# A change to a kernel

A Trainium2 kernel in raw Bass for eight cores. Each change is traced through the code before it is run; then its result is given, and at the end why.

## The inputs

From the reference program:

~~~python
kernel_name = 'mk_seq_preln_d2_jaxref_r8_b1bc8b'
~~~

The reference program's inputs, by name, type and shape, before any split over the cores:

~~~text
L0_attn_x: float32 [8, 256, 128]
L0_attn_Wqkv: float32 [128, 384]
L0_attn_Wproj: float32 [128, 128]
L0_attn_cascade_w: float32 [15]
L0_ffn_w1_w: float32 [512, 128]
L0_ffn_w1_s: float32 [512]
L0_ffn_w2_w: float32 [512, 128]
L0_ffn_w2_s: float32 [512]
L0_ffn_h1_w: float32 [512, 512]
L0_ffn_h1_s: float32 [512]
L0_ffn_h2_w: float32 [512, 512]
L0_ffn_h2_s: float32 [512]
L0_ffn_w3_w: float32 [128, 512]
L0_ffn_w3_s: float32 [128]
L1_attn_W_q: float32 [128, 128]
L1_attn_W_k: float32 [128, 128]
L1_attn_W_v: float32 [128, 128]
L1_attn_W_o: float32 [128, 128]
L1_attn_R: float32 [8, 16]
L1_ffn_gate_w: float32 [128, 8]
L1_ffn_gate_b: float32 [8]
L1_ffn_w1: float32 [8, 128, 512]
L1_ffn_w3: float32 [8, 128, 512]
L1_ffn_w2: float32 [8, 512, 128]
~~~

## The kernel

This version passes the check below. Parts that the changes do not touch are left out, as marked.

~~~python
from contextlib import ExitStack
import numpy as np
import concourse.bass as bass
from concourse import mybir
ALU = mybir.AluOpType
ACT = mybir.ActivationFunctionType
F32 = mybir.dt.float32
BF16 = mybir.dt.bfloat16
I32 = mybir.dt.int32
AX = mybir.AxisListType
P = 128
NCORES, T, D = 8, 256, 128
TB = T // P
BANK = 512
H, HD = 16, 8
HID = 512
HT = HID // P
C, CP = 25, 32
TOP = 32
BITS = 16
ITERS = 10
HG = 4
NG = H // HG
# ... lines 24 to 31 left out
QK_AT = (CP, 2 * CP, 0, 0)
# ... lines 33 to 43 left out
class LayerNorm:
    def __init__(self, nc, r, turn, tp, idle, summed=None):
        self.nc, self.r, self.turn, self.tp, self.idle, self.summed = nc, r, turn, tp, idle, summed
        self.rows = [r.x[:, tb, :] if summed is None else summed[:, tb, 0:D] for tb in range(TB)]
    def vector(self, dve):
        nc, r, turn, sems = self.nc, self.r, self.turn, self.r.norm_sems
        twice, inverse, guess, deviation, root = (r.norm_small[:, i, :] for i in range(5))
        for tb in range(TB):
# ... lines 52 to 56 left out
        for tb in range(TB):
# ... lines 58 to 62 left out
        nc.vector.reciprocal(inverse, twice).then_inc(sems.inverted, 1)
        dve.wait_ge(sems.rooted, turn + 1)
        nc.vector.reciprocal(guess, deviation).then_inc(sems.guessed, 1)
        dve.wait_ge(sems.inverted, turn + 1)
        dve.wait_ge(sems.guessed, turn + 1)
        for tb in range(TB):
            nc.vector.tensor_scalar(root[:, tb:tb + 1], deviation[:, tb:tb + 1], inverse[:, tb:tb + 1], guess[:, tb:tb + 1],
                                    ALU.mult, ALU.add).then_inc(sems.refined, 1)
        for tb in range(TB):
# ... lines 72 to 80 left out
        for tb in range(TB):
            pe.wait_ge(sems.normed, TB * turn + tb + 1)
            nc.tensor.transpose(self.tp[:, tb, 0:P], r.xn[:, tb, :], r.ident[:]).then_inc(sems.turned, 1)
    def scalar(self, act):
# ... lines 85 to 88 left out
        nc.scalar.activation(r.norm_small[:, 3, :], r.norm_moments[:, :, 1], ACT.Sqrt, bias=r.eps[:, 0:1], scale=4.0).then_inc(sems.rooted, 1)
        nc.scalar.activation(r.norm_early[:, 1, :], r.eps[:], (ACT.Exp, ACT.Silu, ACT.Exp, ACT.Silu)[turn])
        if self.summed is not None:
            for tb in range(TB):
                act.wait_ge(sems.normed, TB * turn + tb + 1)
                nc.scalar.activation(r.x[:, tb, :], self.rows[tb], ACT.Copy)
        act.wait_ge(sems.turned, TB * turn + 1)
        nc.scalar.activation(r.xnT[:, 0:P], self.tp[:, 0, 0:P], ACT.Copy)
# ... lines 97 to 126 left out
def project_rotated(nc, r):
    with ExitStack() as ctx:
        def sem(name):
            return ctx.enter_context(nc.semaphore(f"p0_{name}"))
# ... lines 131 to 138 left out
        def _(pe):
# ... lines 140 to 144 left out
            for tb in range(TB):
                last = nc.tensor.matmul(pv[:, tb * D:(tb + 1) * D], r.xnT[:, tb * P:(tb + 1) * P], r.wqkv0[:, 2 * D:3 * D],
# ... lines 147 to 166 left out
        def _(act):
            act.wait_ge(values_ready, 1)
            nc.scalar.activation(r.v0[:].rearrange("p t d -> p (t d)"), pv[:, 0:TB * D], ACT.Copy)
def cascade_attention(nc, r, a):
    with ExitStack() as ctx:
        def sb(name, shape, dt=F32):
            return ctx.enter_context(nc.sbuf_tensor(f"ca_{name}", shape, dt))
        def sem(name):
            return ctx.enter_context(nc.semaphore(f"ca_{name}"))
# ... lines 176 to 187 left out
        attn = sb("attn", [P, TB, D])
        attnT = sb("attnT", [P, TB, P])
        ps = ctx.enter_context(nc.psum_tensor("ca_ps", [P, 2, BANK], F32))
        pb = ctx.enter_context(nc.psum_tensor("ca_pb", [P, BANK], F32))
        pt = ctx.enter_context(nc.psum_tensor("ca_pt", [P, 2, BANK], F32))
        po = ctx.enter_context(nc.psum_tensor("ca_po", [P, TB, H, HD], F32))
        pf = ctx.enter_context(nc.psum_tensor("ca_pf", [P, TB, BANK], F32))
        (scored, scores_copied, bias_ready, maxed, exped, inverted, mixed, turned, probT_copied, weighed,
         all_inverted, normed, attn_turned, attnT_copied) = (sem(n) for n in (
             "scored scores_copied bias_ready maxed exped inverted mixed turned probT_copied weighed "
             "all_inverted normed attn_turned attnT_copied").split())
        block = ctx.enter_context(nc.Block())
        norm = LayerNorm(nc, r, 1, pt, pb[:], pf)
        @block.sync
        def _(sp):
            load_rest(sp, r, a)
        @block.gpsimd
        def _(pool):
            mask_queries(nc, pool, r, EARLY, H)
# ... lines 207 to 213 stand in the diff
            pool.wait_ge(r.stacks_cleared, 3)
            nc.gpsimd.memset(r.v32[:, :, :, HD:HD + 1], 1.0)
            pool.wait_ge(r.ff_w_loaded, 16 * 10)
            nc.gpsimd.tensor_tensor(r.w3T[:], r.w3T[:], r.s3[:].unsqueeze(1).broadcast_to((P, HT, D)), ALU.mult)
        @block.tensor
        def _(pe):
            def score(h):
                pe.wait_ge(r.masked, h + 1)
                if h >= 2:
                    pe.wait_ge(scores_copied, h - 1)
                for tb in range(TB):
                    mine = slice(AT[tb].stop - P, AT[tb].stop)
                    nc.tensor.matmul(ps[:, h % 2, AT[tb]], r.queries[:, h, tb * P:(tb + 1) * P], r.kT[:, 0:KEYS[tb]],
                                     start=True, stop=False, skip_group_check=True)
                    last = nc.tensor.matmul(ps[:, h % 2, mine], r.ident_b[:], r.causal[:], start=False, stop=True,
                                            skip_group_check=True)
                last.then_inc(scored, 1)
            def bias(h):
                for n, tb in enumerate(ORDER):
                    pe.wait_ge(mixed, TB * (h - 1) + n + 1)
                    last = nc.tensor.matmul(pb[:, 0:KEYS[tb]], mix[:, (h - 1) % 2, tb:tb + 1].broadcast_to((P, P)),
                                            prob[:, (h - 1) % 2, AT[tb]], start=(n == 0), stop=(n == TB - 1),
                                            skip_group_check=True)
# ... lines 237 to 244 left out
            def weigh(h):
                pe.wait_ge(probT_copied, h + 1)
                own = slice(h * HD, (h + 1) * HD)
                nc.tensor.matmul(po[:, 0, h, :], probT[:, h % 2, 0:P], r.v0[:, 0, own], start=True, stop=True,
                                 skip_group_check=True)
                nc.tensor.matmul(po[:, 1, h, :], probT[:, h % 2, P:2 * P], r.v0[:, 0, own], start=True, stop=False,
                                 skip_group_check=True)
                nc.tensor.matmul(po[:, 1, h, :], probT[:, h % 2, 2 * P:3 * P], r.v0[:, 1, own], start=False, stop=True,
                                 skip_group_check=True).then_inc(weighed, 1)
# ... lines 254 to 270 left out
            for tb in range(TB):
                nc.tensor.matmul(pf[:, tb, 0:D], r.ident[:], r.x[:, tb, :], start=True, stop=False)
# ... lines 273 to 275 left out
            for tb in range(TB):
                pe.wait_ge(attnT_copied, tb + 1)
                nc.tensor.matmul(pf[:, tb, 0:D], attnT[:, tb, :], r.wo0[:], start=False, stop=True).then_inc(r.x_made, 1)
            norm.tensor(pe)
        @block.scalar
        def _(act):
            def copy_scores(h):
# ... lines 283 to 285 left out
                nc.scalar.activation(scores[:, h % 2, :], ps[:, h % 2, 0:P + T], ACT.Copy, scale=-1.0).then_inc(scores_copied, 1)
            def exps(h):
                for n, tb in enumerate(ORDER):
# ... lines 289 to 291 left out
                    nc.scalar.activation(prob[:, h % 2, AT[tb]], biased[:, h % 2, AT[tb]], ACT.Exp, scale=-1.0,
# ... lines 293 to 299 left out
            nc.scalar.activation(attnT[:, 0, :], pt[:, 0, 0:P], ACT.Copy).then_inc(attnT_copied, 1)
            norm.scalar(act)
        @block.vector
        def _(dve):
            def peak(h):
# ... lines 305 to 307 left out
                for tb in ORDER:
                    if h:
                        nc.vector.tensor_tensor_reduce(biased[:, h % 2, AT[tb]], scores[:, h % 2, AT[tb]], pb[:, 0:KEYS[tb]],
                                                       op0=ALU.add, op1=ALU.min, scale=1.0, scalar=2 * BIG,
# ... lines 312 to 315 left out
            def mixing(h):
                for n, tb in enumerate(ORDER):
                    dve.wait_ge(exped, TB * h + n + 1)
                    nc.vector.reciprocal(rden[:, h % 2, tb:tb + 1], den[:, tb, h:h + 1]).then_inc(inverted, 1)
                    dve.wait_ge(inverted, TB * h + n + 1)
# ... lines 321 to 335 left out
            nc.vector.reciprocal(rall[:], den[:]).then_inc(all_inverted, 1)
# ... lines 337 to 345 left out
def feed_forward(nc, r):
    with ExitStack() as ctx:
        def sb(name, shape, dt=F32):
            return ctx.enter_context(nc.sbuf_tensor(f"ff_{name}", shape, dt))
        def sem(name):
            return ctx.enter_context(nc.semaphore(f"ff_{name}"))
# ... lines 352 to 360 left out
        def _(pe):
            pe.wait_ge(r.ff_w_loaded, 16 * 10)
            for f in range(HT):
                own = slice(f * P, (f + 1) * P)
                nc.tensor.matmul(pu[:, f, 0:T], r.w1T[:, own], r.xnT[:], start=True, stop=True)
                nc.tensor.matmul(pu[:, f, T:2 * T], r.w2T[:, own], r.xnT[:], start=False, stop=True,
                                 skip_group_check=True).then_inc(up, 1)
# ... lines 368 to 381 left out
            for k in range(HT):
                pe.wait_ge(gelued, HT + k + 1)
                for tb in range(TB):
                    last = nc.tensor.matmul(po[:, tb, 0:D], hid[:, 2, k, tb * P:(tb + 1) * P], r.w3T[:, k, :],
# ... lines 386 to 390 left out
        def _(act):
            act.wait_ge(r.ff_w_loaded, 16 * 10)
            for f in range(HT):
# ... lines 394 to 396 left out
                nc.scalar.activation(gate[:, f % 2, :], pu[:, f, 0:T], ACT.Silu, scale=r.s1[:, f:f + 1]).then_inc(gated, 1)
            for layer in range(2):
                for f in range(HT):
                    act.wait_ge(summed, layer * HT + f + 1)
                    nc.scalar.activation(hid[:, layer + 1, f, :], ph[:, f % 2, 0:T], ACT.Gelu,
                                         scale=(r.sh1, r.sh2)[layer][:, f:f + 1]).then_inc(gelued, 1)
            norm.scalar(act)
        @block.vector
        def _(dve):
# ... lines 406 to 410 left out
            for tb in range(TB):
                dve.wait_ge(out_ready, tb + 1)
                nc.vector.tensor_tensor(r.x[:, tb, :], r.x[:, tb, :], po[:, tb, 0:D], ALU.add).then_inc(r.x_made, 1)
            norm.vector(dve)
def project_hashed(nc, r):
    with ExitStack() as ctx:
        def sem(name):
            return ctx.enter_context(nc.semaphore(f"p1_{name}"))
# ... lines 419 to 424 left out
        def _(pe):
            pe.wait_ge(r.attn1_w_loaded, 16 * 4)
            for s in range(2):
                nc.tensor.matmul(pp[:, s, 0:T], r.wqkv1[:, s * D:(s + 1) * D], r.xnT[:], start=True, stop=True).then_inc(projected, 1)
            pe.wait_ge(r.hash_loaded, 16 * H)
            pe.wait_ge(q_ready, 1)
            for tb in range(TB):
                nc.tensor.matmul(ph[:, tb, 0:H * BITS], r.q1T[:, tb * P:(tb + 1) * P], r.hash_rows[:], start=True,
# ... lines 433 to 435 left out
        def _(act):
            act.wait_ge(projected, 1)
            nc.scalar.activation(r.q1T[:], pp[:, 0, 0:T], ACT.Copy).then_inc(q_ready, 1)
        @block.vector
        def _(dve):
            dve.wait_ge(projected, 2)
            nc.vector.tensor_copy(r.k1T[:], pp[:, 1, 0:T])
            for tb in range(TB):
                dve.wait_ge(hashed, tb + 1)
                nc.vector.tensor_scalar(r.bits[:, tb, :, 0, :], ph[:, tb, 0:H * BITS].rearrange("p (h i) -> p h i", i=BITS),
                                        0.0, None, ALU.is_le).then_inc(signed, 1)
            for tb in range(TB):
                dve.wait_ge(signed, tb + 1)
                nc.vector.tensor_scalar(r.bits[:, tb, :, 1, :], r.bits[:, tb, :, 0, :], -1.0, 1.0, ALU.mult, ALU.add)
def clustered_attention(nc, r):
    with ExitStack() as ctx:
        def sb(name, shape, dt=F32):
            return ctx.enter_context(nc.sbuf_tensor(f"cl_{name}", shape, dt))
        def sem(name):
            return ctx.enter_context(nc.semaphore(f"cl_{name}"))
        def per_group(name):
            return [sem(f"{name}{g}") for g in range(NG)]
        rounds = ITERS + 1
        LAG = 2
# ... lines 460 to 466 stand in the diff
        parts = sb("parts", [P, 2, 3, T], BF16)
        W = HG * CP
        ROUNDS = TOP // 8
        GP = HG * TB
        GIVEN = HG * (HD + 1)
        cent_own = sb("cent_own", [P, H * CP])
        cl_size = sb("cl_size", [P, NG])
        cl_rsize = sb("cl_rsize", [P, NG])
        scale = sb("scale", [P, NG])
        top_logit = sb("top_logit", [P, NG, 2])
        total = sb("total", [P, NG, 2])
        ex = sb("ex", [P, NG, T])
        work = sb("work", [P, NG, T])
        best = sb("best", [P, NG, TOP])
        mass = sb("mass", [P, NG])
        base = sb("base", [P, NG, T])
        baseT = sb("baseT", [P, NG, T])
        labelT_f = sb("labelT_f", [P, NG, T])
        given = sb("given", [P, NG, HG, HD + 1])
        peak = sb("peak", [P, NG, GP])
        probT = sb("probT", [P, HG, TB, T])
        outT = sb("outT", [P, 2, T])
        rden = sb("rden", [P, TB, HG])
        factor = sb("factor", [P, TB, HG])
        picked = sb("picked", [P, TB, HG, HD])
        attn = sb("attn", [P, TB, D])
        attnT = sb("attnT", [P, TB, P])
        ps = ctx.enter_context(nc.psum_tensor("cl_ps", [P, 2, BANK], F32))
        pst = ctx.enter_context(nc.psum_tensor("cl_pst", [P, 2, BANK], F32))
        pm = ctx.enter_context(nc.psum_tensor("cl_pm", [P, NG, T], BF16))
        pw = ctx.enter_context(nc.psum_tensor("cl_pw", [P, TB, T], F32))
# ... lines 498 to 504 stand in the diff
        tokens_at = slice(3 * P, 3 * P + NG)
# ... lines 506 to 514 stand in the diff
         bars, far_bars, rows_moved) = (sem(n) for n in (
             "tallied summed cl_sized size_inverted scale_ready cent_ready labels_turned labelT_copied logits_ready peaked "
             "logit_maxed softmaxed total_inverted base_ready base_turned base_copied valued masked gave kept own_labels "
             "bars far_bars rows_moved").split())
        (scored, maxed, peak_split, parts_ready, turned, rows_ready, scoredT, exped, weighed, outT_copied, out_turned,
         den_inverted, factored, picked_ready, out_ready, featuresT, features_copied) = (sem(n) for n in (
             "scored maxed peak_split parts_ready turned rows_ready scoredT exped weighed outT_copied out_turned "
             "den_inverted factored picked_ready out_ready featuresT features_copied").split())
        taken, topped, massed, mass_given = (per_group(n) for n in ("taken", "topped", "massed", "mass_given"))
        final = len(steps) - NG
        block = ctx.enter_context(nc.Block())
        norm = LayerNorm(nc, r, 3, ps, po_bank[:], pst)
        @block.tensor
        def _(pe):
            def clear_counts():
                for b in range(2):
                    nc.tensor.matmul(ps[:, b, 0:2 * P], r.warm[:, 0:P], r.warm[:, 0:2 * P], start=True, stop=True)
            def count(n, g):
                if n >= NG:
# ... lines 534 to 540 stand in the diff
                        nc.tensor.matmul(ps[j * CP:(j + 1) * CP, n % 2, at],
# ... lines 542 to 557 stand in the diff
                pe.wait_ge(scaled, n + 1)
                if n >= len(steps) - 2:
                    pe.wait_ge(labelled, n - 1)
                for tb in range(TB):
                    last = nc.tensor.transpose(pst[:, n % 2, tb * P:(tb + 1) * P], far_rows[:, n % 2, tb * P:(tb + 1) * P], r.ident[:])
                last.then_inc(by_token, 1)
            def turn_bits():
                for tb in range(TB):
                    for g in range(NG):
                        last = nc.tensor.transpose(bits_at[tb][:, g, :],
                                                   r.bits[:, tb, g * HG:(g + 1) * HG, :, :].rearrange("p j e i -> p (j e i)"),
                                                   r.ident_b[:])
                    last.then_inc(bits_turned, 1)
            def project_by_tokens(i):
                third = (0, 2)[i]
                if i:
                    pe.wait_ge(q1_ready, 1)
                for tb in range(TB):
                    last = nc.tensor.matmul(po_bank[:, i * TB * D + tb * D:i * TB * D + (tb + 1) * D], r.xnT[:, tb * P:(tb + 1) * P],
                                            r.wqkv1[:, third * D:(third + 1) * D], start=True, stop=True)
                last.then_inc(by_tokens, 1)
            def sum_queries(g):
                for i in range(3):
                    for tb in range(TB):
                        last = nc.tensor.matmul(pn[:, g * W:(g + 1) * W], r.qtok[:, i, tb, :], group_labels(g, tb),
                                                start=(i == tb == 0), stop=(i == 2 and tb == TB - 1))
                last.then_inc(summed, 1)
            def tally(g):
                for tb in range(TB):
                    last = nc.tensor.matmul(ps[:, 0, tokens_at][:, g:g + 1], group_labels(g, tb), r.ones_b[:, 0:1],
                                            start=(tb == 0), stop=(tb == TB - 1), skip_group_check=True)
                last.then_inc(tallied, 1)
            def turn_labels(g):
                for tb in range(TB):
                    last = nc.tensor.transpose(pm[:, g, tb * P:(tb + 1) * P], group_labels(g, tb), r.ident_b[:])
                last.then_inc(labels_turned, 1)
# ... lines 594 to 600 stand in the diff
            def turn_base(g):
                pe.wait_ge(base_ready, g + 1)
                if g:
                    pe.wait_ge(kept, g)
                for t in range(TB):
                    last = nc.tensor.transpose(pbase[:, t * P:(t + 1) * P], base[:, g, t * P:(t + 1) * P], r.ident[:])
                last.then_inc(base_turned, 1)
            def value(g):
                pe.wait_ge(base_copied, g + 1)
                for t in range(TB):
                    last = nc.tensor.matmul(pbase[:, rest_at].rearrange("p (j d) -> p j d", d=HD), baseT[:, g, t * P:(t + 1) * P],
                                            r.v32[:, t, g * HG:(g + 1) * HG, 0:HD], start=(t == 0), stop=(t == TB - 1))
                last.then_inc(valued, 1)
            def give(g):
                pe.wait_ge(masked, g + 1)
# ... lines 616 to 620 left out
            def score(h):
# ... lines 622 to 628 left out
                for tb in range(TB):
                    last = nc.tensor.matmul(ps[:, h % 2, tb * T:(tb + 1) * T], r.qs[:, h, tb * P:(tb + 1) * P], r.ks[:, h, :],
                                            start=True, stop=True)
                last.then_inc(scored, 1)
            def turn_parts(g):
# ... lines 634 to 636 left out
                for tb in range(TB):
                    last = nc.tensor.transpose(pm[:, 0, tb * P:(tb + 1) * P], group_labels(g, tb), r.ident_b[:])
# ... lines 639 to 650 left out
            def weigh(g, heads):
# ... lines 652 to 654 left out
                for kb in range(TB):
                    for j in heads:
                        last = nc.tensor.matmul(pw[j * CP:(j + 1) * CP, 0, :], r.v32[:, kb, g * HG + j, :], probT[:, j, kb, :],
                                                start=(kb == 0), stop=(kb == TB - 1), skip_group_check=True)
                last.then_inc(weighed, len(heads))
            def turn_out(g):
                pe.wait_ge(outT_copied, g + 1)
                if g:
                    pe.wait_ge(picked_ready, g)
                for tb in range(TB):
                    last = nc.tensor.transpose(po[:, tb, :, :].rearrange("p j c -> p (j c)"), outT[:, g % 2, tb * P:(tb + 1) * P],
                                               r.ident[:])
                last.then_inc(out_turned, 1)
            pe.wait_ge(r.masks_loaded, 16 * 4)
            clear_counts()
            for n, g in steps:
# ... lines 671 to 681 stand in the diff
                    project_by_tokens(1)
                if n == 8:
                    pe.wait_ge(v_ready, 1)
                if n >= 8:
# ... lines 686 to 692 stand in the diff
            pe.wait_ge(labelled, final + 1)
            sum_queries(0)
            tally(0)
            turn_distance(len(steps) - 2)
            logits(0)
            turn_distance(len(steps) - 1)
            turn_labels(0)
            pe.wait_ge(cl_sized, 1)
            for g in range(1, NG):
                pe.wait_ge(labelled, final + g + 1)
                sum_queries(g)
            for g in range(1, NG):
                tally(g)
            pe.wait_ge(labelT_copied, 1)
            for g in range(1, NG):
# ... lines 708 to 733 left out
            pe.wait_ge(softmaxed, NG)
# ... lines 735 to 771 left out
            value(3)
            weigh(3, (0, 1))
            weigh(3, (2, 3))
            give(3)
            for tb in range(TB):
                nc.tensor.matmul(pst[:, tb, 0:D], r.ident[:], r.x[:, tb, :], start=True, stop=False)
            turn_out(NG - 1)
            keep_warm(nc, r, pw[:].rearrange("p b t -> p (b t)"), 5)
            for tb in range(TB):
                pe.wait_ge(out_ready, NG)
                nc.tensor.transpose(ps[:, tb, 0:P], attn[:, tb, :], r.ident[:]).then_inc(featuresT, 1)
            for tb in range(TB):
                pe.wait_ge(features_copied, TB)
                nc.tensor.matmul(pst[:, tb, 0:D], attnT[:, tb, :], r.wo1[:], start=False, stop=True).then_inc(r.x_made, 1)
            norm.tensor(pe)
        @block.scalar
# ... lines 788 to 798 stand in the diff
                act.wait_ge(logit_maxed, g + 1)
                nc.scalar.activation(ex[:, g, :], pl[g], ACT.Exp, bias=top_logit[:, g, 1:2], scale=scale[:, g:g + 1],
                                     accum_out=total[:, g, 0:1]).then_inc(softmaxed, 1)
            def finish(g):
                act.wait_ge(total_inverted, g + 1)
                act.wait_ge(topped[g], 1)
                nc.scalar.activation(base[:, g, :], work[:, g, :], ACT.Relu, scale=total[:, g, 1:2]).then_inc(base_ready, 1)
            def copy_labels(first, last):
                act.wait_ge(labels_turned, last)
                nc.scalar.activation(labelT_f[:, first:last, :], pm[:, first:last, :], ACT.Copy).then_inc(labelT_copied, 1)
            def copy_base(g):
                act.wait_ge(base_turned, g + 1)
                nc.scalar.activation(baseT[:, g, :], pbase[:, 0:T], ACT.Copy).then_inc(base_copied, 1)
            def keep(g):
                act.wait_ge(gave, g + 1)
                dst = r.base_out[:, :, g * HG:(g + 1) * HG, :].rearrange("p t j d -> p t (j d)")
                nc.scalar.activation(dst, pbase[:, given_at].rearrange("p (t n) -> p t n", t=TB), ACT.Copy).then_inc(kept, 1)
            def copy_rows(h):
                g, j = h // HG, h % HG
                act.wait_ge(turned, g + 1)
                own = slice(j * CP, (j + 1) * CP)
                nc.scalar.activation(r.qs[own, h, :], pm[own, 0, :], ACT.Copy).then_inc(rows_ready, 1)
            def raise_bars(g, heads):
                act.wait_ge(topped[g], 1)
                for j in heads:
                    own = slice(j * CP, j * CP + C)
                    nc.scalar.activation(r.ks[own, g * HG + j, :], work[own, g, :], ACT.Copy, scale=-BIG, bias=-BIG).then_inc(bars, 1)
            def exps(h):
# ... lines 827 to 829 left out
                nc.scalar.activation(probT[:, h % HG, :, :].rearrange("p b t -> p (b t)"), pst[:, h % 2, :], ACT.Exp, scale=SCALE).then_inc(exped, 1)
            def copy_out(g):
# ... lines 832 to 834 left out
                nc.scalar.activation(outT[:, g % 2, :], pw[:, 0, :], ACT.Copy).then_inc(outT_copied, 1)
            for n, g in steps:
                fill(n)
                if n < TB:
                    act.wait_ge(bits_turned, n + 1)
                    nc.scalar.activation(r.bitsT[:, :, n * P:(n + 1) * P], bits_at[n], ACT.Copy, scale=-1.0,
                                         bias=1.0).then_inc(bits_copied, 1)
                if n == LAG:
                    act.wait_ge(by_tokens, 1)
                    nc.scalar.activation(r.q1[:], po_bank[:, 0:TB * D], ACT.Copy).then_inc(q1_ready, 1)
                if n == LAG + 2:
                    act.wait_ge(by_tokens, 2)
                    nc.scalar.activation(r.v32[:, :, :, 0:HD],
                                         po_bank[:, TB * D:2 * TB * D].rearrange("p (t h d) -> p t h d", t=TB, h=H),
                                         ACT.Copy).then_inc(v_ready, 1)
                if n >= 1:
                    scale_distance(n - 1)
            scale_distance(len(steps) - 1)
            softmax(0)
            copy_labels(0, 1)
            copy_labels(1, NG)
# ... lines 856 to 907 left out
            nc.scalar.activation(attnT[:, 0, :], ps[:, 0, 0:P], ACT.Copy).then_inc(features_copied, 1)
            norm.scalar(act)
        @block.gpsimd
        def _(pool):
            def split_part(s, i):
                src = (r.q1T, r.k1T, r.q1)[s][:]
                to = [parts[:, s, m, :] if s < 2 else r.qtok[:, m, :, :].rearrange("p t d -> p (t d)") for m in range(3)]
                if i:
                    pool.wait_ge(split_steps, 4 * s + i)
# ... lines 917 to 923 left out
                op.then_inc(split_steps, 1)
# ... lines 925 to 927 left out
            def place_labels(g):
                pool.wait_ge(labelT_copied, 1 if g == 0 else 2)
                for j in range(HG):
                    own = slice(j * CP, (j + 1) * CP)
# ... lines 932 to 936 left out
            def raise_far_bars(g):
                pool.wait_ge(topped[g], 1)
                pool.wait_ge(own_labels, min(NG, g + 1) * HG)
                for j in (2, 3):
                    own = slice(j * CP, j * CP + C)
# ... lines 942 to 952 left out
        def _(sp):
            for s in range(2):
                sp.wait_ge(split_steps, 4 * (s + 1))
                sp.dma_start(r.parts_dram[s].rearrange("a p t -> p a t"), parts[:, s, :, :]).then_inc(stored, 16)
            sp.wait_ge(stored, 16 * 2)
            sp.wait_ge(r.stacks_cleared, 2)
            for s, (dst, slots) in enumerate(((r.qs, Q_SLOTS), (r.ks, K_SLOTS))):
                for i, part in enumerate(slots):
                    for j in range(HG):
                        at = QK_AT[j] + i * HD
                        sp.dma_start(dst[at:at + HD, j::HG, :], r.parts_dram[s, part].rearrange(
                            "(g j d) t -> j d g t", j=HG, d=HD)[j]).then_inc(r.stacks_loaded, 16)
        @block.vector
        def _(dve):
            def move(n, g):
                dve.wait_ge(filled_ready, n + 1)
                nc.vector.copy_predicated(spread[:, g, :, 0:C],
# ... lines 970 to 977 stand in the diff
                dve.wait_ge(by_token, n + 1)
                nc.vector.tensor_reduce(least[:, g, :].rearrange("p (t j) -> p t j", t=TB), by_cluster(n), AX.X,
                                        ALU.min).then_inc(leasts, 1)
            def label(n, g):
                dve.wait_ge(leasts, n + 1)
                nc.vector.tensor_tensor(r.label[:, :, g * HG:(g + 1) * HG, 0:C], by_cluster(n),
                                        least[:, g, :].rearrange("p (t j) -> p t j", t=TB).unsqueeze(3).broadcast_to((P, TB, HG, C)),
                                        ALU.is_equal).then_inc(labelled, 1)
            def centroids(g):
                dve.wait_ge(summed, 1 if g == 0 else NG)
                own = slice(g * W, (g + 1) * W)
                nc.vector.tensor_tensor(cent_own[:, own], pn[:, own], r.head_mask[:, own], ALU.mult).then_inc(cent_ready, 1)
            def count_tokens(first, last):
                dve.wait_ge(tallied, last)
                nc.vector.tensor_scalar(cl_size[:, first:last], ps[:, 0, tokens_at][:, first:last], 1.0, None,
                                        ALU.max).then_inc(cl_sized, 1)
            def invert_sizes(first, last):
                dve.wait_ge(cl_sized, 1 if first == 0 else 2)
                nc.vector.reciprocal(cl_rsize[:, first:last], cl_size[:, first:last]).then_inc(size_inverted, 1)
            def scales(first, last):
                dve.wait_ge(size_inverted, 1 if first == 0 else 2)
                nc.vector.tensor_scalar(scale[:, first:last], cl_rsize[:, first:last], SCALE, None, ALU.mult).then_inc(scale_ready, 1)
# ... lines 1000 to 1002 left out
            def scale_top(g):
                dve.wait_ge(peaked, g + 1)
                dve.wait_ge(scale_ready, 1 if g == 0 else 2)
                nc.vector.tensor_tensor(top_logit[:, g, 1:2], top_logit[:, g, 0:1], scale[:, g:g + 1],
                                        ALU.mult).then_inc(logit_maxed, 1)
            def invert_total(g):
                dve.wait_ge(softmaxed, g + 1)
                nc.vector.reciprocal(total[:, g, 1:2], total[:, g, 0:1]).then_inc(total_inverted, 1)
# ... lines 1011 to 1025 left out
            def give_mass(g):
                dve.wait_ge(massed[g], 1)
                dve.wait_ge(total_inverted, g + 1)
                nc.vector.tensor_scalar(given[:, g, :, HD], r.pair_mask[:, :, HD], mass[:, g:g + 1], total[:, g, 1:2],
# ... lines 1030 to 1034 left out
            def peaks(h):
                g, j = h // HG, h % HG
                dve.wait_ge(scored, h + 1)
                nc.vector.tensor_reduce(peak[:, g, j * TB:(j + 1) * TB], ps[:, h % 2, :].rearrange("p (b t) -> p b t", b=TB), AX.X, ALU.max,
                                        negate=True).then_inc(maxed, 1)
            def first_part(g):
                dve.wait_ge(maxed, (g + 1) * HG)
                nc.vector.tensor_copy(r.label[:, :, g * HG:(g + 1) * HG, C].rearrange("p t j -> p j t"),
                                      peak[:, g, :].rearrange("p (j t) -> p j t", t=TB)).then_inc(peak_split, 1)
            def second_part(g):
                first, second = (r.label[:, :, g * HG:(g + 1) * HG, C + m].rearrange("p t j -> p j t") for m in range(PARTS))
# ... lines 1046 to 1048 left out
            def move_rows(h):
                g, j = h // HG, h % HG
                dve.wait_ge(turned, g + 1)
                own = slice(j * CP, (j + 1) * CP)
                nc.vector.tensor_copy(r.qs[own, h, :], pm[own, 0, :]).then_inc(rows_moved, 1)
            def invert_den(g):
                dve.wait_ge(out_turned, g + 1)
                nc.vector.reciprocal(rden[:], po[:, :, :, HD]).then_inc(den_inverted, 1)
            def factors(g):
                dve.wait_ge(kept, g + 1)
                dve.wait_ge(den_inverted, g + 1)
                nc.vector.tensor_tensor(factor[:], rden[:], r.base_out[:, :, g * HG:(g + 1) * HG, HD], ALU.mult).then_inc(factored, 1)
            def exact_part(g):
                dve.wait_ge(factored, g + 1)
                nc.vector.tensor_tensor(picked[:], po[:, :, :, 0:HD], factor[:].unsqueeze(3).broadcast_to((P, TB, HG, HD)),
                                        ALU.mult).then_inc(picked_ready, 1)
            def add_rest(g):
                dve.wait_ge(picked_ready, g + 1)
                nc.vector.tensor_tensor(attn[:, :, g * HG * HD:(g + 1) * HG * HD].rearrange("p t (j d) -> p t j d", d=HD),
                                        picked[:], r.base_out[:, :, g * HG:(g + 1) * HG, 0:HD], ALU.add).then_inc(out_ready, 1)
            def combine(g):
                invert_den(g)
                factors(g)
# ... lines 1072 to 1082 stand in the diff
            centroids(0)
            count_tokens(0, 1)
            invert_sizes(0, 1)
            nearest(*before_last)
            scales(0, 1)
            top(0)
            scale_top(0)
            label(*before_last)
            nearest(*last)
            label(*last)
            take(0, 0)
            invert_total(0)
            take(0, 1)
            count_tokens(1, NG)
            take(0, 2)
            centroids(1)
            invert_sizes(1, NG)
            take(0, 3)
            scales(1, NG)
# ... lines 1102 to 1189 left out
            nc.vector.tensor_copy(attnT[:, 1, :], ps[:, 1, 0:P]).then_inc(features_copied, 1)
            norm.vector(dve)
def mixture(nc, r, out_dram):
    with ExitStack() as ctx:
        def sb(name, shape, dt=F32):
            return ctx.enter_context(nc.sbuf_tensor(f"me_{name}", shape, dt))
        def sem(name):
            return ctx.enter_context(nc.semaphore(f"me_{name}"))
# ... lines 1198 to 1217 left out
        top, total, rtotal, pair, rpair = (small[:, i, :] for i in range(5))
        units = [(e, f) for e in range(E) for f in range(HT)]
        @block.tensor
        def _(pe):
            def up_project(u):
# ... lines 1223 to 1226 left out
                nc.tensor.matmul(pu[:, u % DEEP, T:2 * T], r.e_w3[:, e, f * P:(f + 1) * P], r.xnT[:], start=False,
                                 stop=True, skip_group_check=True).then_inc(up, 1)
            def down(u):
# ... lines 1230 to 1233 left out
                for tb in range(TB):
                    last = nc.tensor.matmul(po[:, e % 2, tb * D:(tb + 1) * D], hid[:, u % DEEP, tb * P:(tb + 1) * P],
                                            r.e_w2[:, e * HT + f, :], start=(f == tb == 0), stop=(f == HT - 1),
                                            skip_group_check=True)
# ... lines 1238 to 1260 left out
        def _(dve):
# ... lines 1262 to 1268 left out
            def add_expert(e):
# ... lines 1270 to 1272 left out
                for tb in range(TB):
                    nc.vector.scalar_tensor_tensor(r.x[:, tb, :], po[:, e % 2, tb * D:(tb + 1) * D], comb[:, tb, e:e + 1],
# ... lines 1275 to 1285 left out
            def softmax_logits():
                dve.wait_ge(exped, 1)
                nc.vector.tensor_reduce(total, prob[:, :, 0:E], AX.X, ALU.add).then_inc(step, 1)
                dve.wait_ge(step, 6)
                nc.vector.reciprocal(rtotal, total).then_inc(step, 1)
# ... lines 1291 to 1301 left out
            def weights():
# ... lines 1303 to 1306 left out
                nc.vector.reciprocal(rpair, pair).then_inc(step, 1)
# ... lines 1308 to 1344 left out
def load_rest(sp, r, a):
# ... lines 1346 to 1350 left out
    sp.dma_start(r.s3[:], a["L0_ffn_w3_s"].unsqueeze(0).broadcast_to((P, D))).then_inc(r.ff_w_loaded, 16)
    for i, name in enumerate(("L1_attn_W_q", "L1_attn_W_k", "L1_attn_W_v")):
        sp.dma_start(r.wqkv1[:, i * D:(i + 1) * D], a[name]).then_inc(r.attn1_w_loaded, 16)
    sp.dma_start(r.wo1[:], a["L1_attn_W_o"]).then_inc(r.attn1_w_loaded, 16)
    sp.wait_ge(r.consts_ready, 2)
    for h in range(H):
        sp.dma_start(r.hash_rows[h * HD:(h + 1) * HD, h * BITS:(h + 1) * BITS], a["L1_attn_R"]).then_inc(r.hash_loaded, 16)
    for dst, name in ((r.label, "first_labels"), (r.ties, "tie_rows"),
# ... lines 1359 to 1365 left out
def turn_rotary_weights(nc, pool, r):
    pool.wait_ge(r.wqkv0_loaded, 16)
    for odd in range(2):
        for s in range(2):
            src = r.wqkv0[:, s * D:(s + 1) * D].rearrange("p (h i e) -> p h i e", i=HD // 2, e=2)[:, :, :, odd]
            dst = r.wrot[:, odd, s, :].rearrange("p (h a i) -> p h a i", a=2, i=HD // 2)
            nc.gpsimd.tensor_copy(dst, src.unsqueeze(2).broadcast_to((P, H, 2, HD // 2))).then_inc(r.rotary_weights, 1)
def program(nc, a, out):
    with ExitStack() as ctx:
        def sb(name, shape, dt=F32):
            return ctx.enter_context(nc.sbuf_tensor(name, shape, dt))
        r = Resident()
        r.x, r.xn, r.xnT = sb("x", [P, TB, D]), sb("xn", [P, TB, D]), sb("xnT", [P, T])
# ... lines 1379 to 1381 left out
        r.norm_small, r.norm_early = sb("norm_small", [P, 5, TB]), sb("norm_early", [P, 2, TB])
        r.wqkv0, r.wo0, r.rot = sb("wqkv0", [P, 3 * D]), sb("wo0", [P, D]), sb("rot", [P, 2, 2, T])
        r.wrot, r.cascade = sb("wrot", [P, 2, 2, D]), sb("cascade", [P, H - 1])
        r.cascade_t = sb("cascade_t", [P, H - 1])
        r.head_rows = sb("head_rows", [P, H])
        r.qT, r.kT, r.v0 = sb("qT", [P, T]), sb("kT", [P, T]), sb("v0", [P, TB, D])
        r.queries = sb("queries", [P, H, T])
        r.w1T, r.w2T = sb("w1T", [P, HID]), sb("w2T", [P, HID])
        r.h1T, r.h2T = sb("h1T", [P, HT, HID]), sb("h2T", [P, HT, HID])
        r.w3T, r.s3 = sb("w3T", [P, HT, D]), sb("s3", [P, D])
        r.s1, r.s2, r.sh1, r.sh2 = (sb(n, [P, HT]) for n in ("s1", "s2", "sh1", "sh2"))
        r.wqkv1, r.wo1 = sb("wqkv1", [P, 3 * D]), sb("wo1", [P, D])
        r.q1T, r.k1T, r.q1 = sb("q1T", [P, T]), sb("k1T", [P, T]), sb("q1", [P, TB * D])
        r.qtok = sb("qtok", [P, 3, TB, D], BF16)
        r.v32 = sb("v32", [P, TB, H, CP])
# ... lines 1397 to 1403 stand in the diff
        r.qs, r.ks = sb("qs", [P, H, T], BF16), sb("ks", [P, H, T], BF16)
        r.parts_dram = nc.dram_tensor("qk_parts", [2, 3, P, T], BF16, kind="Internal").ap()
        r.e_w1, r.e_w3 = sb("e_w1", [P, E, HID]), sb("e_w3", [P, E, HID])
        r.e_w2 = sb("e_w2", [P, E * HT, D])
        r.gate_w, r.gate_b = sb("gate_w", [P, E]), sb("gate_b", [P, E])
        def sem(name):
            return ctx.enter_context(nc.semaphore(name))
        r.x_loaded, r.ident_loaded, r.masks_loaded = sem("x_loaded"), sem("ident_loaded"), sem("masks_loaded")
        r.wqkv0_loaded, r.rot_loaded, r.cascade_loaded = sem("wqkv0_loaded"), sem("rot_loaded"), sem("cascade_loaded")
        r.attn_w_loaded, r.ff_w_loaded, r.attn1_w_loaded = sem("attn_w_loaded"), sem("ff_w_loaded"), sem("attn1_w_loaded")
        r.hash_loaded, r.moe_w_loaded = sem("hash_loaded"), sem("moe_w_loaded")
        r.out_stored, r.warm_ready = sem("out_stored"), sem("warm_ready")
        r.x_made, r.norm_sems = sem("x_made"), NormSemaphores()
        (r.norm_sems.stats_ready, r.norm_sems.aggregated, r.norm_sems.var_ready, r.norm_sems.rooted, r.norm_sems.inverted, r.norm_sems.guessed, r.norm_sems.refined,
         r.norm_sems.normed, r.norm_sems.turned) = (
             sem(f"norm_{n}") for n in "stats_ready aggregated var_ready rooted inverted guessed refined normed turned".split())
# ... lines 1420 to 1429 left out
def shape_constants():
# ... lines 1431 to 1446 left out
    init = (np.arange(C) * (T - 1) / (C - 1)).astype(np.int64)
    pick = np.zeros((P, TB, H, CP), bf)
# ... lines 1449 to 1451 left out
    k["tie_rows"] = (np.arange(P) % CP * 2.0 ** -19).astype(f).reshape(P, 1)
    own = np.arange(P)[:, None] // CP == np.arange(HG)[None, :]
    k["head_rows"] = (np.arange(P)[:, None] // HD == np.arange(H)[None, :]).astype(f)
    k["head_mask"] = np.repeat(k["head_rows"], CP, axis=1)
    k["pair_mask"] = own[:, :, None].astype(f) * np.ones((1, 1, HD + 1), f)
    return k
def kernel(**inputs):
# ... lines 1459 to 1471 left out
    out = nc.dram_tensor("out", (T, D), F32, kind="ExternalOutput").ap()
# ... lines 1473 to 1477 left out
~~~

## The check

Each version is built for the chip and then run in the instruction-level simulator with its race detector on. The run must end, and the outputs must be finite and agree with the reference within bounds. A version can fail by a data race, a semaphore race, a deadlock, NaN or inf, wrong values, a read of memory that it has not written, or a refusal by the build. The simulator fills memory that was never written with NaN and refuses most reads of bytes that still belong to an earlier tile.

## Change 1, to the kernel above

~~~diff
--- before.py
+++ after.py
@@ -207,7 +207,8 @@
             nc.gpsimd.memset(r.spread[:, :, :, 0:C], 0.0)
             nc.gpsimd.memset(r.spread[:, :, :, C:CP], 1.0)
             nc.gpsimd.memset(r.ones_b[:], 1.0)
-            nc.gpsimd.memset(r.share_b[:], 1.0 / BITS)
+            nc.gpsimd.memset(r.floor_b[:, 0:1], 0.0)
+            nc.gpsimd.memset(r.floor_b[:, 1:2], 2.0 ** -47)
             nc.gpsimd.memset(r.qs[:], 0.0).then_inc(r.stacks_cleared, 1)
             nc.gpsimd.memset(r.ks[:], 1.0).then_inc(r.stacks_cleared, 1)
             nc.gpsimd.memset(r.v32[:], 0.0).then_inc(r.stacks_cleared, 1)
@@ -460,7 +461,7 @@
         steps = [(n, n % NG) for n in range(rounds * NG)]
         spread = r.spread
         filled = sb("filled", [P, 2, C])
-        rsize = sb("rsize", [P, 2])
+        rsize, fresh = sb("rsize", [P, NG]), sb("fresh", [P, 2])
         far_rows = sb("far_rows", [P, 2, T])
         least = sb("least", [P, NG, TB * HG])
         left = sb("left", [P, 3, T])
@@ -498,7 +499,8 @@
         po_bank = ctx.enter_context(nc.psum_tensor("cl_po", [P, BANK], F32))
         po = po_bank[:, 0:TB * HG * CP].rearrange("p (t j c) -> p t j c", t=TB, c=CP)
         pbase = ctx.enter_context(nc.psum_tensor("cl_pbase", [P, BANK], F32))
-        bits_at = (pm[:, :, 0:P], pw[:].rearrange("p b t -> p (b t)").bitcast(BF16).rearrange("p (g t) -> p g t", g=NG)[:, :, 0:P])
+        filled_at = pm[:].rearrange("p g t -> p (g t)").bitcast(F32)[:, 0:C]
+        bits_at = (po_bank[:, TB * D:2 * TB * D].bitcast(BF16).rearrange("p (g t) -> p g t", g=NG), pw[:].rearrange("p b t -> p (b t)").bitcast(BF16).rearrange("p (g t) -> p g t", g=NG)[:, :, 0:P])
         pn = po_bank[:]
         pl = (ps[:, 1, 0:T], pst[:, 0, 0:T], pst[:, 1, 0:T], pw[:, 1, :])
         pd = (pbase[:, 0:T], pw[:, 0, :])
@@ -506,9 +508,9 @@
         def group_labels(g, tb):
             return r.label[:, tb, g * HG:(g + 1) * HG, :].rearrange("p h c -> p (h c)")
         rest_at, given_at = (slice(T, T + HG * HD), slice(T + HG * HD, T + HG * HD + TB * GIVEN))
-        (labelled, counted, filled_ready, moved, totalled, inverted, far, scaled, by_token, leasts, split_steps, stored, bits_turned,
+        (labelled, counted, filled_ready, moved, inverted, sized, far, scaled, by_token, leasts, split_steps, stored, bits_turned,
          bits_copied, by_tokens, q1_ready, v_ready) = (sem(n) for n in (
-             "labelled counted filled_ready moved totalled inverted far scaled by_token leasts split_steps stored bits_turned "
+             "labelled counted filled_ready moved inverted sized far scaled by_token leasts split_steps stored bits_turned "
              "bits_copied by_tokens q1_ready v_ready").split())
         (tallied, summed, cl_sized, size_inverted, scale_ready, cent_ready, labels_turned, labelT_copied, logits_ready, peaked,
          logit_maxed, softmaxed, total_inverted, base_ready, base_turned, base_copied, valued, masked, gave, kept, own_labels,
@@ -534,7 +536,9 @@
                     pe.wait_ge(labelled, n - NG + 1)
                 elif n >= 2:
                     pe.wait_ge(moved, n - 1)
-                    pe.wait_ge(inverted, n - 1)
+                    pe.wait_ge(sized, n)
+                if n >= 1:
+                    pe.wait_ge(filled_ready, n)
                 for tb in range(TB):
                     for j in range(HG):
                         at = slice(j * CP, j * CP + C)
@@ -542,16 +546,17 @@
                                          r.bits[:, tb, g * HG + j, :, :].rearrange("p e i -> p (e i)"), r.label[:, tb, g * HG + j, 0:C],
                                          start=(tb == 0), stop=(tb == TB - 1), skip_group_check=True)
                     for j in range(HG):
-                        last = nc.tensor.matmul(ps[j * CP:(j + 1) * CP, n % 2, P:P + C], r.ones_b[:], r.label[:, tb, g * HG + j, 0:C],
-                                                start=False, stop=(tb == TB - 1), skip_group_check=True)
+                        nc.tensor.matmul(filled_at[j * CP:(j + 1) * CP, :], r.ones_b[:], r.label[:, tb, g * HG + j, 0:C],
+                                         start=(tb == 0), stop=(tb == TB - 1), skip_group_check=True)
+                    for j in range(HG):
+                        nc.tensor.matmul(ps[j * CP:(j + 1) * CP, n % 2, 2 * P:2 * P + 2], r.label[:, tb, g * HG + j, :],
+                                         r.ones_b[:, 0:2], start=False, stop=False, skip_group_check=True)
+                for j in range(HG):
+                    last = nc.tensor.matmul(ps[j * CP:(j + 1) * CP, n % 2, 2 * P:2 * P + 2], r.ones_b[:], r.floor_b[:],
+                                            start=False, stop=True, skip_group_check=True)
                 last.then_inc(counted, 1)
-            def total(n, g):
+            def distance(n, g):
                 pe.wait_ge(moved, n + 1)
-                for j in range(HG):
-                    last = nc.tensor.matmul(ps[j * CP:(j + 1) * CP, n % 2, 2 * P:2 * P + 1], spread[:, g, j, :], r.share_b[:],
-                                            start=True, stop=True, skip_group_check=True)
-                last.then_inc(totalled, 1)
-            def distance(n, g):
                 nc.tensor.matmul(pd[n % 2], spread[:, g, :, :].rearrange("p j c -> p (j c)"), r.bitsT[:, g, :],
                                  start=True, stop=True).then_inc(far, 1)
             def turn_distance(n):
@@ -594,7 +599,7 @@
             def logits(g):
                 pe.wait_ge(cent_ready, g + 1)
                 if g == 0:
-                    pe.wait_ge(inverted, len(steps))
+                    pe.wait_ge(sized, len(steps) + 1)
                 if g in (1, 2):
                     pe.wait_ge(labelled, len(steps) - 2 + g)
                 nc.tensor.matmul(pl[g], cent_own[:, g * W:(g + 1) * W], r.k1T[:], start=True, stop=True).then_inc(logits_ready, 1)
@@ -671,11 +676,9 @@
                 count(n, g)
                 if n == 0:
                     turn_bits()
-                if n >= 1:
-                    total(*steps[n - 1])
                 if n == 1:
+                    pe.wait_ge(bits_copied, TB)
                     project_by_tokens(0)
-                    pe.wait_ge(bits_copied, TB)
                 if n >= 1:
                     distance(*steps[n - 1])
                 if n == 3:
@@ -686,7 +689,6 @@
                     nc.tensor.matmul(po_bank[:, 0:T], r.warm[:, 0:P], r.warm[:, 0:T], start=True, stop=True)
                 if n >= 2:
                     turn_distance(n - 2)
-            total(*steps[-1])
             distance(*steps[-1])
             pe.wait_ge(v_ready, 1)
             pe.wait_ge(split_steps, 3 * 4)
@@ -788,11 +790,11 @@
         def _(act):
             def fill(n):
                 act.wait_ge(counted, n + 1)
-                nc.scalar.activation(filled[:, n % 2, :], ps[:, n % 2, P:P + C], ACT.Copy).then_inc(filled_ready, 1)
+                nc.scalar.activation(filled[:, n % 2, :], filled_at, ACT.Copy).then_inc(filled_ready, 1)
             def scale_distance(n):
-                act.wait_ge(inverted, n + 1)
+                act.wait_ge(sized, n + 2)
                 act.wait_ge(far, n + 1)
-                nc.scalar.activation(far_rows[:, n % 2, :], pd[n % 2], ACT.Identity, scale=rsize[:, n % 2:n % 2 + 1],
+                nc.scalar.activation(far_rows[:, n % 2, :], pd[n % 2], ACT.Identity, scale=rsize[:, n % NG:n % NG + 1],
                                      bias=r.ties[:, 0:1]).then_inc(scaled, 1)
             def softmax(g):
                 act.wait_ge(scale_ready, 1 if g == 0 else 2)
@@ -970,8 +972,12 @@
                                           filled[:, n % 2, :].bitcast(I32).unsqueeze(1).broadcast_to((P, HG, C)),
                                           ps[:, n % 2, 0:P].rearrange("p (j c) -> p j c", c=CP)[:, :, 0:C]).then_inc(moved, 1)
             def invert(n):
-                dve.wait_ge(totalled, n + 1)
-                nc.vector.reciprocal(rsize[:, n % 2:n % 2 + 1], ps[:, n % 2, 2 * P:2 * P + 1]).then_inc(inverted, 1)
+                dve.wait_ge(counted, n + 1)
+                nc.vector.reciprocal(fresh[:, n % 2:n % 2 + 1], ps[:, n % 2, 2 * P + 1:2 * P + 2]).then_inc(inverted, 1)
+            def keep_size(n, g):
+                dve.wait_ge(inverted, n + 1)
+                nc.vector.copy_predicated(rsize[:, g:g + 1], ps[:, n % 2, 2 * P:2 * P + 1].bitcast(I32),
+                                          fresh[:, n % 2:n % 2 + 1]).then_inc(sized, 1)
             def by_cluster(n):
                 return pst[:, n % 2, 0:T].rearrange("p (t j c) -> p t j c", t=TB, c=CP)[:, :, :, 0:C]
             def nearest(n, g):
@@ -1072,11 +1078,15 @@
                 exact_part(g)
                 add_rest(g)
             dve.wait_ge(r.masks_loaded, 16 * 4)
+            nc.vector.memset(rsize[:], 1.0).then_inc(sized, 1)
+            invert(0)
             for n, g in steps:
                 move(n, g)
                 if n >= LAG:
                     nearest(*steps[n - LAG])
-                invert(n)
+                keep_size(n, g)
+                if n + 1 < len(steps):
+                    invert(n + 1)
                 if n >= LAG:
                     label(*steps[n - LAG])
             before_last, last = steps[-LAG:]
@@ -1397,7 +1407,7 @@
         r.hash_rows = sb("hash_rows", [P, H * BITS])
         r.bits, r.bitsT = sb("bits", [P, TB, H, 2, BITS], BF16), sb("bitsT", [P, NG, T], BF16)
         r.label = sb("label", [P, TB, H, CP], BF16)
-        r.ties, r.ones_b, r.share_b = sb("ties", [P, 1]), sb("ones_b", [P, CP], BF16), sb("share_b", [P, 1], BF16)
+        r.ties, r.ones_b, r.floor_b = sb("ties", [P, 1]), sb("ones_b", [P, CP], BF16), sb("floor_b", [P, 2], BF16)
         r.spread = sb("spread", [P, NG, HG, CP], BF16)
         r.head_mask, r.pair_mask = sb("head_mask", [P, H * CP]), sb("pair_mask", [P, HG, HD + 1])
         r.base_out = sb("base_out", [P, TB, H, HD + 1])
~~~

### Trace

1. Hunks in order.
- `share_b` memset is replaced by two `floor_b` memsets: column 0 is 0.0, column 1 is 2^-47.
- `rsize` goes from [P,2] to [P,NG]; `fresh` [P,2] is new.
- `filled_at` is new: pm's bank as F32, columns 0:25. `bits_at[0]` moves from pm to po_bank columns 256:512.
- Semaphore `totalled` goes and `sized` arrives.
- `count`: waits on `sized` and `filled_ready`; sizes go to `filled_at`; new matmuls write ps columns 256:258.
- `total` is removed; its `moved` wait goes to `distance`.
- `logits(0)` waits `sized` 45.
- PE loop: `bits_copied` is waited before `project_by_tokens(0)`.
- ACT: `fill` reads `filled_at`; `scale_distance` waits `sized` and uses `rsize[n % NG]`.
- DVE: `invert` reads column 257, `keep_size` is new, `rsize` memset is new, `invert(n + 1)` is issued early.
- `floor_b` declared [P,2] BF16.

2. Values. A size is the sum over tokens of `r.label[:, tb, head, :]`, used as stationary, times `ones_b[:, 0:2]`, so partition j*32+c gets the count of cluster c in both columns. The second group adds `ones_b`.T @ `floor_b`: 0 to column 256 and 128·2^-47 = 2^-40 to column 257. For a count of 1 to 256, fp32 absorbs 2^-40. For count 0 the reciprocal is 2^40, finite. The old total was the sum of `spread` over 32 rows (e,i) divided by 16. Each token contributes 16 ones, since `bits[...,1,:]` is 1 minus `bits[...,0,:]`, so the total was the same size.

3. Empty clusters: the old code kept `spread` when `filled` was zero, hence kept the old total. Argument order is out, mask, data, as the bitcast to I32 on the second operand shows in both uses. `keep_size` copies `fresh` where column 256 is nonzero and otherwise keeps `rsize[:, g]`, now one column per group. The kept value is the inverse of the last nonempty size, which matches. Pad rows 25..31 have label columns from `pick = np.zeros(...)`; `label` writes only 0:C, so they count 0 and keep 1.0. The old pad scale differed (128/16 = 8, so 1/8), but `by_cluster` drops the pads. The lines filling `pick` are left out.

4. Are the written bits right in `count`? At tb=0 each quadrant's bits matmul has start=True and clears that bank × quadrant. The size matmul with start=False then finds clear bits in columns 256:258 and overwrites. At tb=1 both add, and the floor matmul adds. No start=True follows in that bank during the count. In pm, the four filled matmuls start at tb=0 in four distinct quadrants and add at tb=1. Off-diagonal ps blocks keep the zeros of `clear_counts`, because start clears bits and not data.

5. Reads of unwritten bytes: `fill` reads all 128 partitions × 25 columns of `filled_at`, and four quadrants of 32 outputs write them. Columns 256 and 257 are written on all 128 partitions because the stationary is 32 wide. `floor_b` and `ones_b` are set in the earlier block, on the queue that wrote `share_b`. `rsize` has its memset before `keep_size(0)`. All closed by writers.

6. ps bank reuse. count(2) waits `moved` 1 and `sized` 2: memset plus keep_size(0). count(3) waits `moved` 2, `sized` 3. From n=4 it waits `labelled` n-3, that is label(n-4), which DVE issues at the end of iteration n-2, after move(n-2), keep_size(n-2) and invert(n-1). So for n=20 the reads of bank 0 for step 18 precede label(16) on a strict FIFO. invert(n-1) reads the other bank and had waited `counted` n.

7. pm reuse. count(n) waits `filled_ready` n, so fill(n-1) has read before the overwrite. After the loop `turn_labels(0)` writes pm; distance(43) waited `moved` 44, and move(43) waited `filled_ready` 44. fill(43) is done. No collision of PE and ACT in that bank.

8. po_bank at the start. `bits_at[0]`: 256 fp32 columns give 512 bf16, four groups of 128, even runs, word aligned. ACT copies it after `bits_turned` 1. `project_by_tokens(0)` writes the same bank, but now after `bits_copied` 2. Without the move this would collide; the moved wait closes it. `project_by_tokens(1)` at n=3 waits `q1_ready`, and `bits_turned` comes before that.

9. Is there a deadlock in the first trips? PE: count(0), turn_bits, count(1) after `filled_ready` 1, then `bits_copied` 2. ACT: fill(0), copy 0, fill(1) on `counted` 2, copy 1. That resolves. DVE: invert(0) on `counted` 1, move(0), keep_size(0), invert(1) on `counted` 2, which needs no DVE result. Iteration 1: invert(2) needs count(2), needing `moved` 1, `sized` 2, both done, and fill(1). PE between: distance(0) needs `moved` 1. ACT scale_distance(0) needs `sized` 2, `far` 1. Iteration 2: nearest(0) needs turn_distance(0), after distance(1) on `moved` 2; fine. invert(3) needs count(3): `moved` 2, `sized` 3, fill(2); ACT reaches fill(2) after scale_distance(0). It needs no label.

10. Middle and end: invert(n+1) stands before label(n-2) in iteration n. count(n+1) needs `labelled` n-2, that is label(n-3), made in iteration n-1. No cycle. At n=43 the guard `n + 1 < len(steps)` skips invert(44). `sized` ends at 1+44 = 45, which is what `logits(0)` waits; it writes ps bank 1, last read by keep_size(43). `tally(0)` writes bank 0 after label(40), behind keep_size(42), and after `moved` 44.

11. SBUF hazards. `scale_distance(n)` waits `sized` n+2 = memset plus keep_size(0..n). Column n%4 is rewritten by keep_size(n+4), whose count needs label(n), which needs scaling n. `fresh[(n+1)%2]` is rewritten by invert(n+1), whose count needs label(n-3) or `sized` n+1, both behind keep_size(n-1). Memset against keep_size(0): keep_size waits `inverted` 1, from an instruction behind the memset on the same strict FIFO, and invert(0) finishes after the memset. `inverted` and `sized` are incremented by DVE only, in order.

12. Operands: `copy_predicated` has its mask in PSUM and data in SBUF, one PSUM input, 4-byte types. The move form already mixes SBUF and PSUM. Both reciprocals read fp32 PSUM. Matmuls are bf16 with fp32 output within one bank. SBUF growth is a few bytes per partition.

13. Removed waits: `totalled` protected `invert` only, now `counted`; `moved` before the spread read is in `distance`; count's wait on `inverted` is subsumed by `sized`.

14. No fault is found. The riskiest new access is the single `filled_at` buffer in pm, rewritten every step, closed by `pe.wait_ge(filled_ready, n)`. The next is the early `invert(n + 1)`, closed by `counted` n+2 and label(n-3). The forecast is a pass, with a small doubt about how the race detector views the memset before `keep_size(0)`.

Verdict before the run: it passes the check (chance of passing: 87 in 100).

### Result

The version passed the check.

## Why change 1 passed

A near version failed with a data race:

~~~text
PsumBankConflict: PSUM bank conflict (core 0): Activation READ(cl_ps) and the earlier DVE READ(cl_ps) both use PSUM bank 0, partitions 0-31, and nothing orders them: the earlier instruction is DVE instruction #198 and engine Activation is only synchronized with DVE instructions through #196.
Prior Instruction I-3510 : DVE Reciprocal wait:S[cl_counted]>=1 out=[dt.float32@cl_fresh_set:[[2, 128], [1, 1]]] in=[dt.float32@cl_ps_set+256:[[1024, 128], [1, 1]]]  update:S[cl_inverted]++1
[cut]
~~~

From that version to this one (the hunks that bear on the fault; 3 others are left out):

~~~diff
--- before.py
+++ after.py
@@ -498,5 +500,6 @@
         po = po_bank[:, 0:TB * HG * CP].rearrange("p (t j c) -> p t j c", t=TB, c=CP)
         pbase = ctx.enter_context(nc.psum_tensor("cl_pbase", [P, BANK], F32))
-        bits_at = (pm[:, :, 0:P], pw[:].rearrange("p b t -> p (b t)").bitcast(BF16).rearrange("p (g t) -> p g t", g=NG)[:, :, 0:P])
+        filled_at = pm[:].rearrange("p g t -> p (g t)").bitcast(F32)[:, 0:C]
+        bits_at = (po_bank[:, TB * D:2 * TB * D].bitcast(BF16).rearrange("p (g t) -> p g t", g=NG), pw[:].rearrange("p b t -> p (b t)").bitcast(BF16).rearrange("p (g t) -> p g t", g=NG)[:, :, 0:P])
         pn = po_bank[:]
         pl = (ps[:, 1, 0:T], pst[:, 0, 0:T], pst[:, 1, 0:T], pw[:, 1, :])
@@ -535,4 +538,6 @@
                     pe.wait_ge(moved, n - 1)
                     pe.wait_ge(sized, n)
+                if n >= 1:
+                    pe.wait_ge(filled_ready, n)
                 for tb in range(TB):
                     for j in range(HG):
@@ -542,9 +547,12 @@
                                          start=(tb == 0), stop=(tb == TB - 1), skip_group_check=True)
                     for j in range(HG):
-                        nc.tensor.matmul(ps[j * CP:(j + 1) * CP, n % 2, P:P + C], r.ones_b[:], r.label[:, tb, g * HG + j, 0:C],
-                                         start=False, stop=(tb == TB - 1), skip_group_check=True)
+                        nc.tensor.matmul(filled_at[j * CP:(j + 1) * CP, :], r.ones_b[:], r.label[:, tb, g * HG + j, 0:C],
+                                         start=(tb == 0), stop=(tb == TB - 1), skip_group_check=True)
                     for j in range(HG):
-                        last = nc.tensor.matmul(ps[j * CP:(j + 1) * CP, n % 2, 2 * P:2 * P + 1], r.label[:, tb, g * HG + j, :],
-                                                r.ones_b[:, 0:1], start=False, stop=(tb == TB - 1), skip_group_check=True)
+                        nc.tensor.matmul(ps[j * CP:(j + 1) * CP, n % 2, 2 * P:2 * P + 2], r.label[:, tb, g * HG + j, :],
+                                         r.ones_b[:, 0:2], start=False, stop=False, skip_group_check=True)
+                for j in range(HG):
+                    last = nc.tensor.matmul(ps[j * CP:(j + 1) * CP, n % 2, 2 * P:2 * P + 2], r.ones_b[:], r.floor_b[:],
+                                            start=False, stop=True, skip_group_check=True)
                 last.then_inc(counted, 1)
             def distance(n, g):
@@ -670,6 +678,6 @@
                     turn_bits()
                 if n == 1:
+                    pe.wait_ge(bits_copied, TB)
                     project_by_tokens(0)
-                    pe.wait_ge(bits_copied, TB)
                 if n >= 1:
                     distance(*steps[n - 1])
@@ -783,5 +791,5 @@
             def fill(n):
                 act.wait_ge(counted, n + 1)
-                nc.scalar.activation(filled[:, n % 2, :], ps[:, n % 2, P:P + C], ACT.Copy).then_inc(filled_ready, 1)
+                nc.scalar.activation(filled[:, n % 2, :], filled_at, ACT.Copy).then_inc(filled_ready, 1)
             def scale_distance(n):
                 act.wait_ge(sized, n + 2)
~~~

The fault to avoid is an Activation read and a DVE read of one `ps` bank after the same `counted` increment. Before the change, `fill(n)` read `ps[:, n % 2, P:P + C]`, but `invert(n)` waited on `totalled`. That followed `moved`, which followed `filled_ready`, so the reciprocal came after the copy. The change lets `invert` run on `counted` alone.

In the near version the copy still read `ps`. Its message names an Activation READ of cl_ps against DVE #198, whose printed form is the Reciprocal of `cl_fresh` waiting `cl_counted` >= 1. The Activation instruction is cut, but the code points to `fill(0)`: it is the only printed Activation read of `ps` bank 0 before `scale_distance(0)`, whose wait on `sized` would order Activation behind that reciprocal. Activation is ordered with DVE only through #196.

Here `filled_at` lies in the `pm` bank, and `nc.scalar.activation(filled[:, n % 2, :], filled_at, ACT.Copy)` takes Activation off `ps` there. `pe.wait_ge(filled_ready, n)` guards the single buffer. The first bit transposes leave `pm` for `po_bank`, so `pe.wait_ge(bits_copied, TB)` moves ahead of `project_by_tokens(0)`.

The message states the rule, and the PSUM skill page agrees: two engines in one bank and quadrant collide, reads against reads included. That page measured wrong data and an error on trn2, so the near version would likely do harm there (not run on a chip).

The trace in hindsight. The forecast was right, but the main hazard was never tested. No step pairs Activation's `fill` with DVE's `invert` in one `ps` bank, or says why `filled_at` left it. Steps 7 and 8 did close the consequences: `pm` reuse by `filled_ready`, `po_bank` by `bits_copied`.

Step 13 is false: "`totalled` protected `invert` only". Through `moved` and `filled_ready` it also kept the reciprocal behind the Activation copy of the same bank.

The recounts hold: 128·2^-47 = 2^-40, `sized` ends at 45, and count(n) from n=4 needs label(n-4). The result settles step 14's doubt about the memset for the checker only. Step 3 leaned on the left-out filling of `pick`.

To carry over. When a wait is replaced by an earlier one so that an engine reads PSUM sooner, list every other engine released by that same increment and compare banks and quadrants, reads against reads included.
